# A change to a kernel

A Trainium2 kernel in raw Bass. Each change is traced through the code before it is run; then its result is given, and at the end why.

## The inputs

From the reference program:

~~~python
kernel_name = 'mk_adaln_attn_ffn_d1_seqx_r8_e2ea29'
~~~

The reference program's inputs, by name, type and shape:

~~~text
x: float32 [8, 128, 128]
fside_BxSxS_0: float32 [8, 128, 128]
itok_B_18_1004: int32 [8]
condB_tauraws: float32 [8]
cond_256: float32 [8, 32]
condB_bn2: float32 [8]
cond_1024: float32 [8, 128]
L0_cond_Wq: float32 [128, 128]
L0_cond_bq: float32 [128]
L0_cond_Wk: float32 [128, 128]
L0_cond_bk: float32 [128]
L0_cond_Wv: float32 [128, 128]
L0_cond_bv: float32 [128]
L0_cond_Wo: float32 [128, 128]
L0_cond_bo: float32 [128]
L0_cond_b_prev: float32 [1, 1, 128]
L0_cond_b_self: float32 [1, 1, 128]
L0_attn_wq: float32 [128, 128]
L0_attn_wkv: float32 [256, 128]
L0_attn_wo: float32 [128, 128]
L0_attn_gamma: float32 [128]
L0_attn_beta: float32 [128]
L0_cond2_tau_ctx: float32 []
L0_cond2_Wg: float32 [128, 256]
L0_cond2_bg: float32 [128]
L0_cond2_Wn1: float32 [32, 128]
L0_cond2_bn1: float32 [32]
L0_cond2_Wsoma: float32 [128, 128]
L0_cond2_bsoma: float32 [128]
L0_cond2_Wtemp: float32 [128, 128]
L0_cond2_btemp: float32 [128]
L0_cond2_Wout: float32 [128, 128]
L0_cond2_gamma: float32 [128]
L0_cond2_beta: float32 [128]
L0_ffn_W1: float32 [8, 128, 512]
L0_ffn_b1: float32 [8, 512]
L0_ffn_W2: float32 [8, 512, 128]
L0_ffn_b2: float32 [8, 128]
L0_ffn_Wr: float32 [128, 8]
L0_ffn_br: float32 [8]
~~~

## The kernel

This version passes the check below. Parts that the changes do not touch are left out, as marked.

~~~python
from contextlib import ExitStack
import concourse.bass as bass
from concourse import mybir
ALU = mybir.AluOpType
ACT = mybir.ActivationFunctionType
AX = mybir.AxisListType
F32 = mybir.dt.float32
BF16 = mybir.dt.bfloat16
I32 = mybir.dt.int32
U32 = mybir.dt.uint32
def fused_layer(nc, A, out):
    NB, T, D = A["x"].shape
# ... lines 13 to 16 left out
    HT = HALF * T
    NT = NB * T
# ... lines 19 to 28 left out
    with ctx:
        sb = lambda name, shape, dt=F32: ctx.enter_context(nc.sbuf_tensor("t_" + name, shape, dt))
        sem = lambda name: ctx.enter_context(nc.semaphore(name))
# ... lines 32 to 44 left out
        pos_row = sb("pos_row", [1, T])
# ... lines 46 to 85 left out
        attn = sb("attn", [128, 2, D])
        attnT = sb("attnT", [128, NT])
# ... lines 88 to 95 left out
        pw_sb = sb("pw_sb", [128, 2, T])
# ... lines 97 to 122 left out
        tempT = attnT
# ... lines 124 to 127 left out
        mean_mat = sb("mean_mat", [128, 128])
        b1_raw = sb("b1_raw", [NE * FC, 128])
        b1T = sb("b1T", [128, NE, FC])
        b1_tile = sb("b1_tile", [128, 2, FC])
        br_bc = sb("br_bc", [128, NE])
        b_raw = sb("b_raw", [NE, D])
        b_rest = sb("b_rest", [NE, D])
        b_parts = sb("b_parts", [NE, 3, D], BF16)
        KROWS = 96
        b_rows = sb("b_rows", [128, NE, D], BF16)[0:KROWS]
        lg = sb("lg", [128, NB, NE])
        lgm = sb("lgm", [128, NB])
        em8 = sb("em8", [128, NE])
        cand = sb("cand", [128, NB, NE])
        emin = sb("emin", [128, NB])
        onehotb = sb("onehotb", [128, 2 * NB, NE], BF16)
        gexp = sb("gexp", [128, NB, NE])
        gsum = sb("gsum", [128, NB])
        trib = sb("trib", [128, 128], BF16)
        k128 = sb("k128", [128, NB])
        cmp = sb("cmp", [128, NE, NB])
        tiles_e = sb("tiles_e", [128, NE])
        tri8 = sb("tri8", [128, NE, NE])
        incl = sb("incl", [128, NE])
        excl = sb("excl", [128, NE])
        slotf = sb("slotf", [128, NB])
        slot = sb("slot", [128, NB], U32)
        tile_no = sb("tile_no", [1, TILES])
        tmap_c = sb("tmap_c", [1, TILES, NE])
        tmap_f = sb("tmap_f", [1, TILES])
        tmap = sb("tmap", [1, TILES], I32)
        zsT = sb("zsT", [128, 2, 128])
        empty_row = sb("empty_row", [128, ROW])
        W2_all = sb("W2", [128, NE, FC, D])
        flat = lambda buf, pattern: buf[:].rearrange(pattern)
        q_room = flat(Kv, "p g t -> p (g t)")
        w_room = flat(Qw, "p g t -> p (g t)")
        v_room = flat(v_pad, "p b h e -> p (b h e)")
        vw_room = flat(vw_pad, "p b h e -> p (b h e)")
        p_room = flat(P, "p n t -> p (n t)")
        cut3 = lambda room, at, n, m: room[:, at:at + n * m].rearrange("p (n m) -> p n m", n=n)
        NG = 4
        Gb = q_room[:, 0:NG * ND * D].rearrange("p (k d c) -> p k d c", k=NG, d=ND)
        gateT, h1T, oT = (v_room[:, i * NT:(i + 1) * NT] for i in range(3))
        h1T = h1T[0:NH1]
        o_raw = cut3(v_room, 3 * NT, NB, D)
        zs = cut3(p_room, 0, TILES, ROW)
        W1 = cut3(w_room, 0, NE, FF)
        W2 = W2_all[:]
        Qp = W2_all[:].rearrange("p e k d -> p (e k d)")[:, 0:2 * NT].rearrange("p (a t) -> p a t", a=2)
        k_last = xT[:, 0:HT]
        wgate = cut3(prodT[:], 0, NB, D)
        ys = cut3(vw_room, 0, TILES, D)
        hsT = cut3(vw_room, TILES * D, 2, FF)
        W1_tile = cut3(vw_room, TILES * D + 2 * FF, 2, FF)
        sel = cut3(Kw[:], 0, NB, T)
        xb = x_tok
        b_dram = dram("b_dram", (3, NE, D), BF16)
        z_dram = dram("z_dram", (TILES * 128, ROW))
        ps = [ctx.enter_context(nc.psum_tensor(f"ps{i}", [128, 512], F32)) for i in range(8)]
        NM = 3
        MAX_BANKS, SCORE_BANKS = ps[0:NM], ps[NM:2 * NM]
        ZS_CUTS = (0, 2, 7, TILES)
        zs_part = lambda i: sum(i >= c for c in ZS_CUTS[1:])
        UNITS = G * NB
        TICKS = UNITS // 2
        PD = 2
        GROUPS = (range(0, HALF), range(HALF, NB - 1), range(NB - 1, NB))
        LAG_SCORES, LAG_VALUES = 3, 4
# ... lines 197 to 202 stand in the diff
        TURNS = WINDOW_AT + NB + 2
        FRONT_AT = WINDOW_AT + HALF + 3
        PIECES = (range(0, 2), range(2, HALF), range(HALF, NB))
        piece_of = lambda b: [b in batches for batches in PIECES].index(True)
        order = [("rowsT", 0), ("trS2_0", 6), ("bcols", 0), ("trS2_1", 6), ("q_0", 1), ("trX_0", 7), ("k_0", 3),
                 ("q_1", 5), ("trX_1", 7), ("k_1", 4)]
        order += [("ks_0", 5), ("trS2_2", 6), ("vs_0", 3), ("trX_2", 7), ("ss_0", 5), ("vp_0", 4), ("q_2", 6),
                  ("k_2", 7), ("ks_1", 7), ("vs_1", 7)]
# ... lines 211 to 217 stand in the diff
            order += {7: [("vp_1", 6)], 9: [("ss_1", 7)], 11: [("wT", 6)], 13: [("bo", 7)], 15: [("wF", 6)]}.get(t, [])
            if t == HAND[0]:
                order += [("bw", 2), ("hq_0", 0), ("hk_0", 1), ("hv_0", 2)]
            if t == WINDOW_AT + 1:
                order += [("wO", 6)]
            if t == HAND[1]:
                order += [("hq_1", 6), ("hk_1", 7), ("hv_1", 6)]
            order += {HAND[1] + 2: [("wC1", 7)], HAND[1] + 3: [("wC2", 6)], HAND[1] + 4: [("wR", 7)],
                      FRONT_AT: [("x1T_0", 6)], FRONT_AT + 1: [("ctxT_0", 7), ("gate_0", 6)],
                      FRONT_AT + 2: [("h1_0", 7)]}.get(t, [])
            w = window_batch(t, 1)
            if w is not None:
                order += [(f"wval_{w}", 4 + w % 2)]
            w = window_batch(t, 2)
            if w is not None:
                order += [(f"y_{w}", 4 + w % 2)]
        later = ["mod_0", "x1T_1", "ctxT_1", "h1_1", "mod_1", "gate_1",
                 "tg_0", "o_0", "tg_1", "o_1", "tg_2", "oT_0", "o_2", "oT_1", "lg_0", "lg_1", "rank"]
        order += [(name, 6 + n % 2) for n, name in enumerate(later)]
        order += [("soma_0", 4), ("soma_1", 5)]
        job = {}
        served = [0] * 8
        for name, bank in order:
            job[name] = (bank, served[bank])
            served[bank] += 1
        bank_full = [sem(f"bank_full{i}") for i in range(8)]
        bank_read = [sem(f"bank_read{i}") for i in range(8)]
        bank_of = lambda name: ps[job[name][0]]
        def job_wait_free(eng, name):
            bank, n = job[name]
            if n:
                eng.wait_ge(bank_read[bank], n)
        def job_full(ins, name):
            ins.then_inc(bank_full[job[name][0]], 1)
        def job_wait_full(eng, name):
            eng.wait_ge(bank_full[job[name][0]], job[name][1] + 1)
        def job_read(ins, name):
            ins.then_inc(bank_read[job[name][0]], 1)
        def job_wait_read(eng, name):
            eng.wait_ge(bank_read[job[name][0]], job[name][1] + 1)
        ld_len, ld_wq, ld_wk, ld_wv = sem("ld_len"), sem("ld_wq"), sem("ld_wk"), sem("ld_wv")
        ld_s2 = [sem("ld_s2_0"), sem("ld_s2_1")]
        ld_x = [sem("ld_x_0"), sem("ld_x_1")]
        ld_rows = sem("ld_rows")
        ld_wb, ld_wcr, ld_c, ld_f, ld_brow = sem("ld_wb"), sem("ld_wcr"), sem("ld_c"), sem("ld_f"), sem("ld_brow")
        ld_f2 = sem("ld_f2")
        ld_tau, ld_braw, ld_g1, ld_blend = sem("ld_tau"), sem("ld_braw"), sem("ld_g1"), sem("ld_blend")
        consts_ready, mask_ready, pos_ready = sem("consts_ready"), sem("mask_ready"), sem("pos_ready")
        valid_ready, sel_ready = sem("valid_ready"), sem("sel_ready")
        vpad_zero, vpad_ones = sem("vpad_zero"), sem("vpad_ones")
        colmask_ready, sel_diag = sem("colmask_ready"), sem("sel_diag")
        rden_ready = sem("rden_ready")
        kv_vector, kv_pool, bias_ready = sem("kv_vector"), sem("kv_pool"), sem("bias_ready")
        negm_zero, negm_turned, negm_added = sem("negm_zero"), sem("negm_turned"), sem("negm_added")
        max_full, max_read = sem("max_full"), sem("max_read")
        scores_full, scores_read = sem("scores_full"), sem("scores_read")
        negm_ready, sshift_ready, wself_ready, wv_ready = sem("negm_ready"), sem("sshift_ready"), sem("wself_ready"), sem("wv_ready")
        attn_ready = sem("attn_ready")
        dve_step, pool_step = sem("dve_step"), sem("pool_step")
        qw_vector, qw_pool, qw_scalar = sem("qw_vector"), sem("qw_pool"), sem("qw_scalar")
        vwpad_zero, wo_g_ready = sem("vwpad_zero"), sem("wo_g_ready")
        window_full, window_read = sem("window_full"), sem("window_read")
        shift_ready, z_scaled = sem("shift_ready"), sem("z_scaled")
        stats_ready = sem("stats_ready")
        mv_ready, rstd_ready = sem("mv_ready"), sem("rstd_ready")
        x1_ready, xb_ready = sem("x1_ready"), sem("xb_ready")
        band_ready = sem("band_ready")
        ema_ready, tau_ready, diff_ready, ema_exp = sem("ema_ready"), sem("tau_ready"), sem("diff_ready"), sem("ema_exp")
# ... lines 286 to 306 left out
        piece = lambda buf, p: buf[..., PIECES[p][0] * T:(PIECES[p][-1] + 1) * T]
        tokens_of = lambda batches: slice(batches[0] * T, (batches[-1] + 1) * T)
# ... lines 309 to 369 left out
        def _(pool):
# ... lines 371 to 380 left out
            pool.iota(pos_row[:], pattern=[[1, T]], base=0, channel_multiplier=0,
# ... lines 382 to 420 left out
            def self_values(b):
                pool.wait_ge(wself_ready, b + 1)
                job_wait_read(pool, f"vs_{half_of(b)}")
                if b >= 2:
                    pool.wait_ge(attn_ready, b - 1)
# ... lines 426 to 428 left out
            def between(b):
# ... lines 430 to 460 left out
                if b == 4:
                    pool.wait_ge(ld_g1, 32)
                    job_wait_full(pool, "trX_1")
# ... lines 464 to 502 left out
            job_wait_full(pool, "trS2_1")
            pool.iota(rows[:, :, TOKEN:TOKEN + 1].bitcast(I32), pattern=[[T, NB], [0, 1]], base=0, channel_multiplier=1)\
# ... lines 505 to 553 left out
        def _(pe):
            def transposes(name, src, count):
                job_wait_free(pe, name)
                for i in range(count):
                    m = pe.transpose(bank_of(name)[:, i * 128:(i + 1) * 128], src(i), ident[:])
                job_full(m, name)
# ... lines 560 to 568 left out
            tok = lambda src: lambda b: src[:, b * T:(b + 1) * T]
# ... lines 570 to 575 left out
            def some_batches(name, batches, lhsT, rhs):
                job_wait_free(pe, name)
                for i, b in enumerate(batches):
                    m = pe.matmul(bank_of(name)[:, i * T:(i + 1) * T], lhsT(b), rhs(b), start=True, stop=True)
# ... lines 580 to 596 left out
            def project_q(p):
                job_wait_read(pe, f"trS2_{p}")
                dense(f"q_{p}", wqkv[:, 0, :], piece(s2T, p), len(PIECES[p]) * T)
            def project_k(p):
                job_wait_read(pe, f"trX_{p}")
                dense(f"k_{p}", wqkv[:, 1, :], piece(xT, p), len(PIECES[p]) * T)
# ... lines 603 to 637 left out
            def row_scores(u, a):
                b, s = u // G, strip(u % G)
                m = pe.matmul(MAX_BANKS[u % NM][:, a * 2 * T:(a + 1) * 2 * T].rearrange("p (g t) -> p g t", g=2),
                              Qp[s, a, b * T:(b + 1) * T], Kv[s, 2 * a:2 * a + 2, b * T:(b + 1) * T], start=True, stop=True)
                if a == 1:
                    m.then_inc(max_full, 1)
            def score(u, g):
                b, s = u // G, strip(u % G)
                m = pe.matmul(SCORE_BANKS[u % NM][:, g * T:(g + 1) * T], Kv[s, g, b * T:(b + 1) * T],
                              Qp[s, g // 2, b * T:(b + 1) * T], start=(g == 0), stop=(g == G - 1))
                if g == G - 1:
                    m.then_inc(scores_full, 1)
            def both_scores(t):
                first, second = t < TICKS, 0 <= t - LAG_SCORES < TICKS
# ... lines 652 to 661 left out
            def maxima_turned(b):
# ... lines 663 to 666 left out
                for a in range(2):
                    m = pe.transpose(ps[7 - b % 2][:, (2 + a) * T:(3 + a) * T], negm[:, b % 2, a, :], ident[:])
                m.then_inc(negm_turned, 1)
            def values(t):
# ... lines 671 to 677 left out
                for odd in range(2):
                    for u in (2 * t, 2 * t + 1):
                        j = u % G
                        for g in range(odd, G, 2):
                            c = 2 * (j % 2) + g // 2
                            m = pe.matmul(bank_of(f"val_{b}")[32 * c:32 * c + 32, j // 2 * T:(j // 2 + 1) * T],
                                          v_pad[:, b, G * j + g, :], P[:, u % NP, g * T:(g + 1) * T],
# ... lines 685 to 725 left out
            def project_window(half):
                job_wait_read(pe, f"attnT_{half * HALF + HALF - 1}")
                if half == 0:
                    job_wait_read(pe, "wF")
                dense(f"hq_{half}", wF[:, 0, :], cut(attnT, half), HT)
                dense(f"hk_{half}", wF[:, 1, :], cut(attnT, half), HT)
            def project_window_v(half):
                four_batches(f"hv_{half}", half, tok(attnT), always(wF[:, 2, :]), D)
            def window_scores(w):
# ... lines 735 to 748 left out
                for j in range(G):
                    s = strip(j)
                    pe.matmul(ps[j][:, :].rearrange("p (g t) -> p g t", g=G), Kw[s, w * T:(w + 1) * T],
                              Qw[s, :, w * T:(w + 1) * T], start=True, stop=False)
                for j in range(G):
                    pe.matmul(ps[j][:, :], identb[:], bc_mid(bandb[:], G), start=False, stop=True).then_inc(window_full, 1)
            def window_values(w):
# ... lines 756 to 760 left out
                for j in range(G):
                    for g in range(G):
                        m = pe.matmul(bank_of(name)[32 * g:32 * g + 32, 0:T], vw_pad[:, w, G * j + g, :],
                                      P[:, (G * w + j) % NP, g * T:(g + 1) * T], start=(j == 0), stop=(j == G - 1))
                job_full(m, name)
            def window_out(w):
# ... lines 767 to 772 left out
                pe.matmul(o, attnT[:, w * T:(w + 1) * T], wo[:], start=True, stop=False)
# ... lines 774 to 787 left out
            def context(half):
                if half == 0:
                    pe.wait_ge(ema_ready, 1)
                by_batch(f"ctxT_{half}", half, [lambda b: x1[:, b, :]], [ema[:, 0, :]], T)
            def hidden(half):
                if half == 0:
                    job_wait_read(pe, "wC1")
                    job_wait_read(pe, "wC2")
                job_wait_read(pe, f"x1T_{half}")
                name = f"h1_{half}"
                job_wait_free(pe, name)
                job_full(pe.matmul(bank_of(name)[0:NH1, :], wn1T[:], cut(x1T, half), start=True, stop=True), name)
            def input_gate(half):
                if half == 0:
                    job_wait_read(pe, "wC1")
                job_wait_read(pe, f"ctxT_{half}")
                by_batch(f"gate_{half}", half, [tok(x1T), tok(ctxT)], [wC[:, 0, :], wC[:, 1, :]], D)
            def modulation(half):
                job_wait_read(pe, f"h1_{half}")
                by_batch(f"mod_{half}", half, [tok(h1T)], [wn2T[:]], ND)
            def soma(half):
                job_wait_read(pe, f"y_{NB - 2 + half}")
                dense(f"soma_{half}", wC[:, 2, :], cut(x1T, half), HT)
            def traces(b):
                pe.wait_ge(blend_vector, b + 1)
                pe.wait_ge(blend_pool, b + 1)
                if b == 0:
                    pe.wait_ge(window_read, UNITS)
                group = [b in batches for batches in GROUPS].index(True)
                i = b - GROUPS[group][0]
                for d in range(ND):
                    m = pe.matmul(ps[group][:, i * T:(i + 1) * T], Gb[:, b % NG, d, :],
                                  ema[:, 1 + d, :], start=(d == 0), stop=(d == ND - 1))
                m.then_inc(blend_used, 1)
            def gate_of(group):
                pe.wait_ge(traces_read, group + 1)
                cs = tokens_of(GROUPS[group])
                dense(f"tg_{group}", wC[:, 3, :], tempT[:, cs], cs.stop - cs.start)
            def output_of(group):
                pe.wait_ge(gated_soma_ready, group + 1)
                by_batch(f"o_{group}", None, [tok(gateT)], [wC[:, 4, :]], D, GROUPS[group])
            bias_columns()
            transpose_self(0)
            input_biases()
            transpose_self(1)
            project_q(0)
            transpose_keys(0)
            project_k(0)
            project_q(1)
            transpose_keys(1)
            project_k(1)
            for t in range(TURNS):
                both_scores(t)
                b = norm_batch(t)
                if b is not None:
                    job_wait_read(pe, f"val_{b}")
                    transposes(f"pvtr_{b}", lambda k: pv_sb[:, b % 2, k * 128:(k + 1) * 128], 2)
                if t == 0:
                    project_self_k(0)
                    transpose_self(2)
                if t == 1:
                    project_self_v(0)
                    transpose_keys(2)
                if t == 2:
                    self_scores(0)
                    project_v(0)
                    project_q(2)
                if t == 3:
                    project_k(2)
                if t == 4:
                    project_self_k(1)
                if t == 5:
                    project_self_v(1)
                if 0 <= t - LAG_VALUES < TICKS:
# ... lines 862 to 867 stand in the diff
                    self_scores(1)
                if t == 11:
                    weights_transposed()
                if t == 13:
# ... lines 872 to 880 stand in the diff
                if t == HAND[0]:
                    window_biases()
                    project_window(0)
                    project_window_v(0)
                if t == WINDOW_AT + 1:
                    weights_window_out()
                if t == HAND[1]:
                    project_window(1)
                    project_window_v(1)
                if t == HAND[1] + 2:
                    trace_weights()
                if t == HAND[1] + 3:
                    small_weights()
                if t == HAND[1] + 4:
                    router_job()
                if t == FRONT_AT:
                    transpose_x1(0)
                if t == FRONT_AT + 1:
                    context(0)
                    input_gate(0)
                if t == FRONT_AT + 2:
                    hidden(0)
                w = window_batch(t, 1)
                if w is not None:
                    window_values(w)
                w = window_batch(t, 2)
                if w is not None:
                    window_out(w)
            soma(0)
            modulation(0)
            traces(0)
            transpose_x1(1)
            context(1)
            hidden(1)
            soma(1)
            traces(1)
            modulation(1)
            input_gate(1)
            traces(2)
            for b in range(3, NB):
                traces(b)
                if b == HALF:
                    gate_of(0)
                if b == NB - 2:
                    output_of(0)
                    gate_of(1)
            def transpose_output(half):
                job_wait_read(pe, ("o_0", "o_2")[half])
                transposes(f"oT_{half}", lambda i: o_raw[:, half * HALF + i, :], HALF)
            def router_logits(half):
                job_wait_read(pe, f"oT_{half}")
                by_batch(f"lg_{half}", half, [tok(oT)], [wr_g[:]], NE)
            output_of(1)
            gate_of(2)
            transpose_output(0)
            output_of(2)
            transpose_output(1)
            router_logits(0)
            router_logits(1)
            pe.wait_ge(onehot_ready, 1)
            pe.wait_ge(rank_consts, 1)
            job_wait_free(pe, "rank")
            bank = bank_of("rank")
            oh = onehotb[:].rearrange("p b e -> p (b e)")
            W = NB * NE
            pe.matmul(bank[:, 0:W], trib[:], oh[:, W:2 * W], start=True, stop=False)
            for k in range(1, NB):
                pe.matmul(bank[:, 0:W], onesb[:], oh[:, W - k * NE:2 * W - k * NE], start=False, stop=(k == NB - 1))
# ... lines 949 to 988 left out
        def _(act):
# ... lines 990 to 997 left out
            def evac(name, dst, bias=None, rows=128):
                add = {} if bias is None else {"bias": bias}
                job_wait_full(act, name)
                fn = ACT.Copy if bias is None else ACT.Identity
                job_read(act.activation(dst, bank_of(name)[0:rows, 0:dst.shape[-1]], fn, **add), name)
            def self_values(half):
                name = f"vs_{half}"
                job_wait_full(act, name)
                job_read(act.activation(v_self[:, batches_of(half), :].rearrange("p b (d h) -> p b h d", h=H),
                                        bank_of(name)[:, :].rearrange("p (b h d) -> p b h d", b=HALF, d=DH), ACT.Copy), name)
            def values_masked(half):
                name = f"vp_{half}"
                job_wait_full(act, name)
# ... lines 1011 to 1015 left out
                                           scale=valid[:, b:b + 1])
                job_read(m, name)
            def queries(buf, half, g, done):
                m = act.activation(buf[:, g, half * HT:half * HT + HT], cut(qd, half), ACT.Copy, scale=colmask[:, g:g + 1])
                if done is not None:
                    m.then_inc(done, 1)
            def queries_of(p):
                name = f"q_{p}"
                if p == 0:
                    act.wait_ge(bias_ready, 1)
                job_wait_full(act, name)
                src = bank_of(name)[:, 0:len(PIECES[p]) * T]
                for a in range(2):
                    act.activation(piece(Qp[:, a, :], p), src, ACT.Identity, scale=pairmask[:, a:a + 1], bias=qbias[:, a:a + 1])
                job_read(act.activation(piece(qd, p), src, ACT.Identity, bias=ecols[:, EQ:EQ + 1]), name)
            evac("trS2_0", piece(s2T, 0))
            evac("trS2_1", piece(s2T, 1))
            job_wait_read(act, "bcols")
            queries_of(0)
            queries_of(1)
            def weights_of(u):
                act.wait_ge(scores_full, u + 1)
                act.activation(P[:, u % NP, :], SCORE_BANKS[u % NM][:, :], ACT.Exp, scale=SCALE).then_inc(scores_read, 1)
            def values_evac(b):
                if b >= 2:
                    job_wait_full(act, f"pvtr_{b - 2}")
                job_wait_full(act, f"val_{b}")
                job_read(act.copy(pv_sb[:, b % 2, :], bank_of(f"val_{b}")[:, 0:2 * T]), f"val_{b}")
            def window_weights(w):
                for j in range(G):
                    act.wait_ge(window_full, G * w + j + 1)
                    if w >= 2 and j == 0:
                        job_wait_full(act, f"wval_{w - 2}")
                    act.activation(P[:, (G * w + j) % NP, :], ps[j][:, :], ACT.Sigmoid, scale=SCALE).then_inc(window_read, 1)
            def window_projections(half):
                if half == 0:
                    job_wait_read(act, "bw")
                evac(f"hq_{half}", cut(qd, half), ecols[:, EWQ:EWQ + 1])
                evac(f"hk_{half}", cut(Kw, half), ecols[:, EWK:EWK + 1])
                job_wait_read(act, f"hq_{half}")
                queries(Qw, half, G - 2, qw_scalar)
            def gelu(name, buf, rows, bias, half):
                job_wait_full(act, name)
                job_read(act.activation(cut(buf, half), bank_of(name)[0:rows, :], ACT.Gelu,
                                        bias=cols[0:rows, bias:bias + 1]), name)
            def gate_sigmoid(half):
                bs = batches_of(half)
                job_wait_read(act, f"gate_{half}")
                act.activation(wgate[:, bs, :], wgate[:, bs, :], ACT.Sigmoid).then_inc(gate_sig, 1)
            def mod_sigmoid(half):
                bs = batches_of(half)
                job_wait_read(act, f"mod_{half}")
                act.activation(mod[:, bs, :], mod[:, bs, :], ACT.Sigmoid).then_inc(mod_sig, 1)
            EMA_AT = LAG_SCORES + 3
            for t in range(TURNS):
                if t == 0:
                    evac("trS2_2", piece(s2T, 2))
                    act.wait_ge(tau_abs, 1)
                    act.activation(tau2[:], tau2[:], ACT.Exp, scale=-1.0).then_inc(tau_exp, 1)
                    act.wait_ge(tau_exp, 1)
                    act.activation(tau2[:], tau2[:], ACT.Ln, bias=1.0).then_inc(tau_exp, 1)
                if t == 1:
                    self_values(0)
                if t == 2:
                    act.wait_ge(valid_ready, 1)
                    values_masked(0)
                    queries_of(2)
                if t == 3:
                    evac("k_2", k_last)
# ... lines 1085 to 1090 stand in the diff
                    values_masked(1)
                b = evac_batch(t)
                if b is not None:
                    values_evac(b)
                if t == EMA_AT:
                    act.wait_ge(tau_ready, 1)
                    act.wait_ge(diff_ready, 1)
                d = t - EMA_AT
                if 0 <= d <= ND:
                    m = act.activation(ema[:, d, :], diff[:], ACT.Exp, scale=tau2[:, d:d + 1])
                    if d == ND:
                        m.then_inc(ema_exp, 1)
                if t == EMA_AT + 4:
                    act.wait_ge(blend_sub, 1)
                    act.activation(blend[:], blend[:], ACT.Exp).then_inc(blend_exp, 1)
                if t >= 2 and t % 2 == 0 and t // 2 - 1 < NB:
                    b = t // 2 - 1
                    act.wait_ge(sshift_ready, b + 1)
# ... lines 1109 to 1118 stand in the diff
                if t == HAND[0]:
                    window_projections(0)
                if t == HAND[1]:
                    window_projections(1)
                if t == FRONT_AT:
                    act.wait_ge(ld_c, 16 * 11)
                    evac("x1T_0", cut(x1T, 0))
                if t == FRONT_AT + 1:
                    evac("ctxT_0", cut(ctxT, 0))
            gate_sigmoid(0)
            gelu("h1_0", h1T, NH1, BN1, 0)
            mod_sigmoid(0)
            evac("x1T_1", cut(x1T, 1))
            evac("ctxT_1", cut(ctxT, 1))
            gelu("h1_1", h1T, NH1, BN1, 1)
            gelu("soma_0", somaT, 128, BSOMA, 0)
            gelu("soma_1", somaT, 128, BSOMA, 1)
            mod_sigmoid(1)
            gate_sigmoid(1)
            def evac_traces(group):
                act.wait_ge(blend_used, GROUPS[group][-1] + 1)
                cs = tokens_of(GROUPS[group])
                act.copy(tempT[:, cs], ps[group][:, 0:cs.stop - cs.start]).then_inc(traces_read, 1)
            def output_gate(group):
                name = f"tg_{group}"
                cs = tokens_of(GROUPS[group])
                job_wait_full(act, name)
                job_read(act.activation(gateT[:, cs], bank_of(name)[:, 0:cs.stop - cs.start], ACT.Sigmoid,
                                        bias=cols[:, BTEMP:BTEMP + 1]), name)
            def evac_output(group):
                name = f"o_{group}"
                batches = GROUPS[group]
                job_wait_full(act, name)
                job_read(act.copy(o_raw[:, batches[0]:batches[-1] + 1, :].rearrange("p b c -> p (b c)"),
                                  bank_of(name)[:, 0:len(batches) * D]), name)
            evac_traces(0)
            output_gate(0)
            evac_traces(1)
            evac_output(0)
            output_gate(1)
            evac_traces(2)
            evac_output(1)
            output_gate(2)
            evac("oT_0", cut(oT, 0))
            evac_output(2)
            def scale_z(half):
                act.wait_ge(shift_ready, half + 1)
                for b in range(half * HALF, half * HALF + HALF):
                    m = act.activation(z[:, b, :], o_raw[:, b, :], ACT.Identity, scale=rstd[:, b:b + 1],
                                       bias=zshift[:, b:b + 1])
                m.then_inc(z_scaled, 1)
            evac("oT_1", cut(oT, 1))
            scale_z(0)
            scale_z(1)
            act.wait_ge(lgm_sub, 1)
            act.activation(gexp[:], gexp[:], ACT.Exp).then_inc(gexp_ready, 1)
            for n in range(TILES):
                act.wait_ge(h_full, n + 1)
                if n >= 2:
                    act.wait_ge(y_full, n - 1)
                for c in range(FC):
                    cs = slice(c * 128, (c + 1) * 128)
                    m = act.activation(hsT[:, n % 2, cs], ps[n % 2][:, cs], ACT.Gelu, bias=b1_tile[:, n % 2, c:c + 1])
                m.then_inc(h_read, 1)
        @block.vector
        def _(dve):
            counts = {}
            def link(ins, s=dve_step):
# ... lines 1187 to 1189 left out
            def link_job(ins, name):
                job_read(ins, name)
                job_wait_read(dve, name)
            def evac_transposes(name, dst):
                job_wait_full(dve, name)
                job_read(dve.tensor_copy(dst, bank_of(name)[:, 0:dst.shape[-1]]), name)
# ... lines 1196 to 1214 left out
            job_wait_full(dve, "rowsT")
            job_read(dve.tensor_copy(cols[:, 0:NROWS], bank_of("rowsT")[:, 0:NROWS]), "rowsT")
# ... lines 1217 to 1222 left out
            job_wait_full(dve, "bcols")
            dve.tensor_tensor(ecols[:, EQ:EK + 1], bank_of("bcols")[:, EQ:EK + 1], cols[:, BQ:BK + 1], ALU.add)
            job_read(dve.tensor_tensor(ecols[:, ES:ES + 1], bank_of("bcols")[:, ES:ES + 1], cols[:, BK:BK + 1], ALU.add), "bcols")
# ... lines 1226 to 1231 left out
            def keys_of(p):
                name = f"k_{p}"
                job_wait_full(dve, name)
                for g in range(G):
                    m = dve.tensor_scalar(piece(Kv[:, g, :], p), bank_of(name)[:, 0:len(PIECES[p]) * T], colmask[:, g:g + 1],
                                          kbias[:, g:g + 1], ALU.mult, ALU.add)
                job_read(m, name)
# ... lines 1239 to 1246 left out
            def self_products(half):
                name = f"ks_{half}"
                job_wait_full(dve, name)
                job_wait_read(dve, f"q_{half + 1}")
                job_read(dve.scalar_tensor_tensor(cut(prodT, half), bank_of(name)[:, :], ecols[:, ES:ES + 1], cut(qd, half),
                                                  ALU.add, ALU.mult), name)
            def self_sums(half):
                name = f"ss_{half}"
                job_wait_full(dve, name)
                job_read(dve.tensor_scalar(nself[:, batches_of(half), :].rearrange("p b h -> p (b h)"),
                                           bank_of(name)[:, 0:HALF * H], -1.0, None, ALU.mult), name)
            def row_max(t):
                dve.wait_ge(max_full, 2 * t + 2)
                for u in (2 * t, 2 * t + 1):
                    b, j = u // G, u % G
                    dve.tensor_reduce(mx[:, b, G * j:G * j + G], MAX_BANKS[u % NM][:, :].rearrange("p (g t) -> p g t", g=G),
                                      AX.X, ALU.max).then_inc(max_read, 1)
# ... lines 1264 to 1284 left out
            def maxima_added(b):
                dve.wait_ge(negm_turned, b + 1)
                q = Qp[:, :, b * T:(b + 1) * T]
                dve.tensor_tensor(q, q, ps[7 - b % 2][:, 2 * T:4 * T].rearrange("p (a t) -> p a t", a=2), ALU.add)\
                    .then_inc(negm_added, 1)
            def normalise(b):
                name = f"pvtr_{b}"
# ... lines 1292 to 1296 left out
                job_wait_full(dve, name)
# ... lines 1298 to 1301 left out
                dve.tensor_tensor(dh(attn[:, k, :]), dh(wv[:, k, :]), bc_mid(rden[:, k, :], DH), ALU.mult).then_inc(attn_ready, 1)
# ... lines 1303 to 1306 left out
            def weights_in():
                job_wait_full(dve, "wT")
# ... lines 1309 to 1314 left out
                job_read(dve.tensor_copy(woT0[:], bank[:, 384:512]), "wT")
            def output_biases():
                job_wait_full(dve, "bo")
                bank = bank_of("bo")
                dve.tensor_tensor(bo_bc[:], bank[:, 0:D], bo_bc[:], ALU.add)
                job_read(dve.tensor_tensor(ecols[:, EO:EO + 1], bank[:, D:D + 1], cols[:, BO:BO + 1], ALU.add), "bo")
            def weights_product():
                job_wait_full(dve, "wF")
                job_read(dve.tensor_copy(wF[:].rearrange("p a c -> p (a c)"), bank_of("wF")[:, 0:3 * D]), "wF")
            def window_biases():
                job_wait_full(dve, "bw")
                bank = bank_of("bw")
                dve.tensor_copy(bvw_bc[:], bank[:, 0:D])
                job_read(dve.tensor_copy(ecols[:, EWQ:EWK + 1], bank[:, D:D + 2]), "bw")
            def window_v(half):
                name = f"hv_{half}"
                job_wait_full(dve, name)
                dve.wait_ge(vwpad_zero, half + 1)
                if half == 0:
                    job_wait_read(dve, "bw")
                bs = batches_of(half)
                src = bank_of(name)[:, :].rearrange("p (b h d) -> p b h d", b=HALF, d=DH)
                added = bvw_bc[:].rearrange("p (h d) -> p h d", d=DH)
                for j in range(G):
                    hs = slice(G * j, G * j + G)
                    m = dve.tensor_tensor(vw_pad[:, bs, hs, DH * j:DH * j + DH], src[:, :, hs, :],
                                          added[:, hs, :].unsqueeze(1).broadcast_to([128, HALF, G, DH]), ALU.add)
                job_read(m, name)
            def window_evac(w):
                name = f"wval_{w}"
                job_wait_full(dve, name)
                if w >= 2:
                    job_wait_full(dve, f"y_{w - 2}")
                job_read(dve.tensor_copy(pw_sb[:, w % 2, :], bank_of(name)[:, 0:T]), name)
            def statistics(src, b, n):
                dve.bn_stats(stats[:, b, :], src).then_inc(stats_ready, 1)
                dve.wait_ge(stats_ready, n + 1)
                dve.bn_aggr(mv[:, b, :], stats[:, b, :]).then_inc(mv_ready, 1)
            def residual(b):
                name = f"y_{b}"
                job_wait_full(dve, name)
                link_job(dve.tensor_tensor(x1[:, b, :], bank_of(name)[:, 0:D], bo_bc[:], ALU.add), name)
                statistics(x1[:, b, :], b, b)
            def add_norm(b):
                if b == 0:
                    dve.wait_ge(ld_g1, 32)
                    dve.wait_ge(xb_ready, 1)
                dve.wait_ge(rstd_ready, b + 1)
                link(dve.scalar_tensor_tensor(x1[:, b, :], x1[:, b, :], mv[:, b, 0:1], gamma1[:], ALU.subtract, ALU.mult))
                dve.scalar_tensor_tensor(x1[:, b, :], x1[:, b, :], rstd[:, b:b + 1], xb[:, b, :], ALU.mult, ALU.add)\
                    .then_inc(x1_ready, 1)
            def gate_sums(half):
                name = f"gate_{half}"
                bs = batches_of(half)
                job_wait_full(dve, name)
                job_read(dve.tensor_tensor(wgate[:, bs, :], bank_of(name)[:, :].rearrange("p (b c) -> p b c", b=HALF),
                                           bc_mid(bg_bc[:], HALF), ALU.add), name)
            def mod_sums(half):
                bs = batches_of(half)
                name = f"mod_{half}"
                job_wait_full(dve, name)
                job_read(dve.tensor_tensor(mod[:, bs, :], bank_of(name)[:, 0:HALF * ND].rearrange("p (b c) -> p b c", b=HALF),
                                           bc_mid(bn2_bc[:], HALF), ALU.add), name)
            def gated_inputs(half):
                bs = batches_of(half)
                dve.wait_ge(gate_sig, half + 1)
                dve.tensor_tensor(wgate[:, bs, :], wgate[:, bs, :], x1[:, bs, :], ALU.mult).then_inc(gated_ready, 1)
            def modulate(half):
                bs = batches_of(half)
                dve.wait_ge(mod_sig, half + 1)
                dve.tensor_scalar(mod[:, bs, :], mod[:, bs, :], 0.5, None, ALU.add).then_inc(mod_ready, 1)
            def blended(b):
                if b % HALF == 0:
                    dve.wait_ge(gated_ready, half_of(b) + 1)
                    dve.wait_ge(mod_ready, half_of(b) + 1)
                if b >= NG:
                    dve.wait_ge(blend_used, b - NG + 1)
                for d in range(ND - PD):
                    m = dve.scalar_tensor_tensor(Gb[:, b % NG, d, :], wgate[:, b, :], mod[:, b, d:d + 1],
                                                 blend[:, d, :], ALU.mult, ALU.mult)
                m.then_inc(blend_vector, 1)
            def gated_soma(group):
                cs = tokens_of(GROUPS[group])
                job_wait_read(dve, f"tg_{group}")
# ... lines 1399 to 1409 stand in the diff
                    select_token_0(2)
                if t == 1:
                    self_products(0)
                    evac_transposes("trX_2", piece(xT, 2))
                if t == 2:
                    self_sums(0)
                    shift(0)
                    shift(1)
                if t == 4:
                    job_wait_read(dve, "k_2")
                    for g in range(G - 2):
                        m = dve.tensor_scalar(piece(Kv[:, g, :], 2), k_last, colmask[:, g:g + 1], kbias[:, g:g + 1], ALU.mult, ALU.add)
                    m.then_inc(kv_vector, 1)
                    dve.wait_ge(tau_exp, 2)
                    link(dve.scalar_tensor_tensor(tau2[:], tau[:], -1.0, tau2[:], ALU.mult, ALU.subtract), tau_ready)
                if t == 5:
                    self_products(1)
                if t == 7:
                    dve.wait_ge(ld_blend, 16)
                    dve.tensor_reduce(bl_small[:], blend[:].rearrange("p d c -> p c d"), AX.X, ALU.max).then_inc(blend_max, 1)
                if t == 9:
                    self_sums(1)
                    shift(8)
                if t == 11:
                    weights_in()
                if t == 13:
                    output_biases()
                if t == 15:
                    weights_product()
                if 2 <= t < TICKS and t != 8:
                    shift(t)
                if t >= 2 and t % 2 == 0 and t // 2 <= NB:
                    maxima_added(t // 2 - 1)
                if t == HAND[0]:
                    window_biases()
                    queries(Qw, lambda a: cut(a, 0), "hq_0", range(G - 2), qw_vector)
                    window_v(0)
                if t == HAND[0] + 1:
                    dve.wait_ge(ld_c, 16 * 11)
                    dve.tensor_scalar(wr_g[:], wr[:], gb2[:, 0:1], None, ALU.mult).then_inc(wrg_ready, 1)
                    dve.wait_ge(blend_sum, 1)
                    dve.reciprocal(bl_small[:], bl_small[:]).then_inc(blend_inv, 1)
                if t == WINDOW_AT + 1:
                    job_wait_full(dve, "wO")
                    job_read(dve.tensor_copy(woT[:], bank_of("wO")[:, 0:D]), "wO")
                if t == HAND[1]:
                    queries(Qw, lambda a: cut(a, 1), "hq_1", range(G - 2), qw_vector)
                    window_v(1)
                if t == HAND[1] + 2:
                    job_wait_full(dve, "wC1")
                    job_read(dve.tensor_copy(wC[:, 0:4, :].rearrange("p g c -> p (g c)"), bank_of("wC1")[:, :]), "wC1")
                if t == HAND[1] + 3:
                    job_wait_full(dve, "wC2")
                    bank = bank_of("wC2")
                    dve.tensor_copy(wC[:, 4, :], bank[:, 0:128])
                    dve.tensor_copy(wn1T[:], bank[:, 128:128 + NH1])
                    dve.tensor_copy(wn2T[:], bank[0:NH1, 160:160 + ND])
                    job_read(dve.tensor_copy(b1T[:].rearrange("p e c -> p (e c)"), bank[:, 256:256 + NE * FC]), "wC2")
                if t == HAND[1] + 4:
                    job_wait_full(dve, "wR")
                    dve.tensor_tensor(br_bc[:], bank_of("wR")[:, NE:2 * NE], br_bc[:], ALU.add)
                    job_read(dve.tensor_tensor(wr_g[:], wr_g[:], bank_of("wR")[:, 0:NE], ALU.subtract), "wR")
                if t == FRONT_AT + 1:
                    gate_sums(0)
                w = window_batch(t, 1)
                if w is not None:
                    window_evac(w)
                w = window_batch(t, 2)
                if w is not None:
                    residual(w)
                w = window_batch(t, 3)
                if w is not None:
# ... lines 1482 to 1505 left out
            for half in range(2):
# ... lines 1507 to 1511 left out
                job_wait_full(dve, name)
# ... lines 1513 to 1523 left out
            job_wait_full(dve, "rank")
# ... lines 1525 to 1578 left out
~~~

## The check

Each version is built for the chip and then run in the instruction-level simulator with its race detector on. The run must end, and the outputs must be finite and agree with the reference within bounds. A version can fail by a data race, a semaphore race, a deadlock, NaN or inf, wrong values, a read of memory that it has not written, or a refusal by the build. The simulator fills memory that was never written with NaN and refuses most reads of bytes that still belong to an earlier tile.

## Change 1, to the kernel above

~~~diff
--- before.py
+++ after.py
@@ -197,6 +197,7 @@
         batch_at = lambda t, lag: (t - lag) // 2 if (t - lag) % 2 == 0 and 0 <= t - lag < TICKS else None
         evac_batch = lambda t: batch_at(t, LAG_VALUES + 1)
         norm_batch = lambda t: batch_at(t, LAG_VALUES + 2)
+        turned_batch = lambda t: NB - 1 if norm_batch(t) == NB - 1 else norm_batch(t - 1) if norm_batch(t - 1) != NB - 1 else None
         HAND = (TICKS, TICKS + LAG_VALUES)
         WINDOW_AT = TICKS + 2
         window_batch = lambda t, lag: t - WINDOW_AT - lag if 0 <= t - WINDOW_AT - lag < NB else None
@@ -211,7 +212,10 @@
         for t in range(TURNS):
             b = norm_batch(t)
             if b is not None:
-                order += [(f"pvtr_{b}", 6 + b % 2), (f"attnT_{b}", 6 + b % 2)]
+                order += [(f"pvtr_{b}", 6 + b % 2)]
+            b = turned_batch(t)
+            if b is not None:
+                order += [(f"attnT_{b}", 6 + b % 2)]
             b = batch_at(t, LAG_VALUES)
             if b is not None:
                 order += [(f"val_{b}", 6 + b % 2)]
@@ -862,6 +866,10 @@
                     values(t - LAG_VALUES)
                 if t >= 2 and t % 2 == 0 and t // 2 <= NB:
                     maxima_turned(t // 2 - 1)
+                b = turned_batch(t)
+                if b is not None:
+                    pe.wait_ge(attn_ready, b + 1)
+                    transposes(f"attnT_{b}", lambda k: attn[:, b % 2, :], 1)
                 if t == 7:
                     project_v(1)
                 if t == 9:
@@ -872,9 +880,6 @@
                     output_biases()
                 if t == 15:
                     weights_product()
-                if b is not None:
-                    pe.wait_ge(attn_ready, b + 1)
-                    transposes(f"attnT_{b}", lambda k: attn[:, b % 2, :], 1)
                 w = window_batch(t, 0)
                 if w is not None:
                     window_scores(w)
@@ -1085,6 +1090,10 @@
                 if 0 <= t - LAG_SCORES < TICKS:
                     weights_of(2 * (t - LAG_SCORES))
                     weights_of(2 * (t - LAG_SCORES) + 1)
+                b = turned_batch(t)
+                if b is not None:
+                    job_wait_full(act, f"attnT_{b}")
+                    job_read(act.copy(attnT[:, b * T:(b + 1) * T], bank_of(f"attnT_{b}")[:, 0:T]), f"attnT_{b}")
                 if t == 5:
                     self_values(1)
                 if t == 7:
@@ -1109,10 +1118,6 @@
                     if b == 0:
                         act.wait_ge(valid_ready, 2)
                     act.activation(w_self[:, b, :], sshift[:, b, :], ACT.Exp, scale=self_scale[:, b:b + 1]).then_inc(wself_ready, 1)
-                b = norm_batch(t)
-                if b is not None:
-                    job_wait_full(act, f"attnT_{b}")
-                    job_read(act.copy(attnT[:, b * T:(b + 1) * T], bank_of(f"attnT_{b}")[:, 0:T]), f"attnT_{b}")
                 w = window_batch(t, 0)
                 if w is not None:
                     window_weights(w)
@@ -1399,11 +1404,11 @@
                 job_wait_read(dve, f"soma_{half_of(GROUPS[group][0])}")
                 dve.tensor_tensor(gateT[:, cs], gateT[:, cs], somaT[:, cs], ALU.mult).then_inc(gated_soma_ready, 1)
             for t in range(TURNS):
+                if t < TICKS:
+                    row_max(t)
                 b = norm_batch(t)
                 if b is not None:
                     normalise(b)
-                if t < TICKS:
-                    row_max(t)
                 if t == 0:
                     decays()
                     dve.wait_ge(sel_diag, 2)
~~~

### Trace

1. Hunks in order.
   - A new `turned_batch`.
   - In `order`, `attnT_b` moves from the `norm_batch` tick to the `turned_batch` tick (banks 6/7).
   - PE: the `attn_ready` wait and `attnT` transpose move to just after `maxima_turned`.
   - ACT: the `attnT` copy moves to just after `weights_of`, and its old block goes.
   - DVE: `row_max(t)` now precedes `normalise(b)`.

2. Ticks. The four-way loops and HALF groups fit NB=8, G=4, T=128, so UNITS=32, TICKS=16, HAND=(16,20), TURNS=28. `norm_batch` gives t=6→0, 8→1, …, 20→7. `turned_batch` gives 7→0, 9→1, …, 19→6, then 20→7 by its first arm. At t=21 `norm_batch(20)` is 7, so the result is None. Each batch is turned exactly once.

3. Does the job numbering still match PE's issue order?
   - Bank 6, ticks 6 to 8: `pvtr_0`, then `attnT_0` and `vp_1` (t=7), then `val_2` (t=8). PE issues the transpose before `project_v(1)`, so this agrees.
   - Bank 7: `pvtr_1` (8), `attnT_1` and `ss_1` (9), `val_3` (10).
   - Middle: `attnT_4` precedes `wF` at t=15.
   - End: `attnT_6` precedes `wO` at t=19. At t=20 the order is `pvtr_7`, `attnT_7`, `hk_1` on bank 7.
   - `val_{b+1}` lies on the other bank, so every per-bank sequence equals the old one and the counts hold.

4. Can the later transpose land inside an open accumulation? `val_b` is open at ticks 2b+4 and 2b+5. `attnT_{b-2}`, same bank, is issued at 2b+3, and `val_b` waits for its read through the bank count. At t=7 the open group is `val_1` on bank 7, while `attnT_0` is on bank 6. The transpose's clearing of written-bits touches only its own bank, so no partial sum is lost.

5. Bank collisions with the maxima columns.
   - `maxima_turned(b)` writes `ps[7 - b % 2]` at t=2b+2, after PE has started `val_{b-1}` there. That start waited for the earlier reads of the bank. For b=3 (t=8, bank 6), `val_2` follows ACT's reads of `attnT_0` and `vp_1`.
   - DVE then reads that bank in `maxima_added(b)`. The new transpose at 2b+3 uses the other bank, whose maxima DVE read last for b-1. The score waits are in left-out lines, but that job also follows `pvtr_{b-2}` and its read.

6. Is `attn[:, b % 2, :]` overwritten too soon? `normalise(2)` rewrites slot 0 at t=10 and `attnT_0` reads it at t=7. `normalise` contains `job_wait_full(dve, name)` for `pvtr_2`, on bank 6 and issued by PE after `attnT_0`. The Trainium skill says matmuls complete in program order, so the count proves the old read is over. The new transpose itself waits `attn_ready >= b+1`.

7. Which orderings did the moved wait provide for others? At t=16 the old wait for `attn_ready` 6 also proved `row_max(15)` finished, since `normalise(5)` came after it on DVE. Then `bw`, `hq_0` and `hk_0` write banks 2, 0 and 1, the former MAX banks, whose job counts say nothing about `max_read`. Now no attn wait stands at t=16. However, `maxima_turned(7)` at t=16 precedes `project_window(0)`. It transposes `negm` for batch 7, a value derived from units 28 to 31, so it must follow both reductions. Its wait is in left-out lines 663-666; the data dependence requires it. DVE's reads of banks 0, 1 and 2 therefore precede those writes.

8. The consumers of `attnT`. `project_window(0)` waits `attnT_3`, now copied at t=13. `project_window(1)` at t=20 waits `attnT_7`, which ACT copies in the same tick. `attnT_6`, on bank 6 at t=19, comes earlier in ACT's FIFO, and `hq_1` on bank 6 also waits past `attnT_6` and `wO`. All four batches are covered.

9. Deadlock? At t=6 DVE runs `row_max(6)`, needing PE's `both_scores(6)`, then `normalise(0)`, needing `pvtr_0`, which follows those scores in PE order anyway. PE at t=7 waits `normalise(0)`, already behind it on DVE. ACT at t=7 runs `weights_of(8)` and `weights_of(9)` first, then waits `attnT_0`; PE reaches that after `values(3)`, which needs only earlier ACT weights. At t=20: `val_7` was evacuated at 19, then `pvtr_7`, `normalise(7)`, `attnT_7`, copy, `hq_1`. No loop forms.

10. Names. `b` is reassigned on PE and ACT, but every later use sets it again or belonged to the removed block. The lambda runs at once. On DVE `row_max` has its own `b`. Operands are the old ones, so legality is unchanged.

11. Weighing. Nothing found breaks. The riskiest spot is the reuse of MAX banks at t=16, closed by `maxima_turned(7)` standing before `project_window(0)`; its printed transpose of `negm` needs all maxima. The residual risk is an ordering in the left-out waits that leaned on the old position. The forecast is a pass.

Verdict before the run: it passes the check (chance of passing: 90 in 100).

### Result

The version passed the check.

## Why change 1 passed

A near version deadlocked:

~~~text
DeadlockException: Deadlock detected!
simulate(): machine quiescent with 23 timeline(s) still parked — deadlock:
  Core 0: ACT waits for PE, PE waits for ACT.
  Core 0: ACT is stuck at I-2479 (EventSemaphore, just before kernel.py:1020): bank_full6 (Sem106) is 7 and must be >= 8. PE I-681 (Matmult, kernel.py:571) would add 1, but comes 3 instructions after I-678, where PE is stuck; 26 more instructions would add to it.
  Core 0: PE is stuck at I-678 (Matmult, kernel.py:571): bank_read6 (Sem114) is 6 and must be >= 7. ACT I-2487 (Activation, kernel.py:1020) would add 1, but comes 8 instructions after I-2479, where ACT is stuck; 27 more instructions would add to it.
[cut]
~~~

From that version to this one:

~~~diff
--- before.py
+++ after.py
@@ -198,5 +198,5 @@
         evac_batch = lambda t: batch_at(t, LAG_VALUES + 1)
         norm_batch = lambda t: batch_at(t, LAG_VALUES + 2)
-        turned_batch = lambda t: norm_batch(t) if norm_batch(t) == NB - 1 else batch_at(t, LAG_VALUES + 3)
+        turned_batch = lambda t: NB - 1 if norm_batch(t) == NB - 1 else norm_batch(t - 1) if norm_batch(t - 1) != NB - 1 else None
         HAND = (TICKS, TICKS + LAG_VALUES)
         WINDOW_AT = TICKS + 2
@@ -1091,4 +1091,8 @@
                     weights_of(2 * (t - LAG_SCORES))
                     weights_of(2 * (t - LAG_SCORES) + 1)
+                b = turned_batch(t)
+                if b is not None:
+                    job_wait_full(act, f"attnT_{b}")
+                    job_read(act.copy(attnT[:, b * T:(b + 1) * T], bank_of(f"attnT_{b}")[:, 0:T]), f"attnT_{b}")
                 if t == 5:
                     self_values(1)
@@ -1115,8 +1119,4 @@
                         act.wait_ge(valid_ready, 2)
                     act.activation(w_self[:, b, :], sshift[:, b, :], ACT.Exp, scale=self_scale[:, b:b + 1]).then_inc(wself_ready, 1)
-                b = turned_batch(t)
-                if b is not None:
-                    job_wait_full(act, f"attnT_{b}")
-                    job_read(act.copy(attnT[:, b * T:(b + 1) * T], bank_of(f"attnT_{b}")[:, 0:T]), f"attnT_{b}")
                 w = window_batch(t, 0)
                 if w is not None:
~~~

The tightest place is tick 7 on bank 6. `served` numbers that bank trS2_0, trS2_1, trS2_2, q_2, val_0, pvtr_0, attnT_0, vp_1, that is 0 to 7. PE issues the `attnT_0` transpose and then `project_v(1)`, whose bank use must wait for `bank_read6` >= 7, the read of `attnT_0`. ACT makes that read. In this version its `act.copy(attnT[...` stands directly after `weights_of`, before `values_masked(1)`, so the read is posted before ACT waits for `vp_1`.

The near version left the copy after the `w_self` activation, below `values_masked(1)`. The message shows the resulting cycle: ACT waits for `bank_full6` >= 8 (vp_1) at 7, while PE waits for `bank_read6` >= 7 at 6, and the missing read comes later on ACT. Names follow from the job numbers. The deciding rule comes from the code: jobs on one bank must be read in `order`, and an engine that reads two of them must take them in that sequence. The Trainium skill calls the ScalarE queue strict FIFO, so ACT cannot skip ahead.

Before the change, ACT copied `attnT_0` at tick 6, ahead of tick 7.

The near `turned_batch` also gave 7 at both t=20 and t=21; its effect alone was not run. The new lambda gives None at t=21.

On a chip. No chip run of this version is shown, and a pass in the simulator leaves that open.

The trace in hindsight. The forecast was right. Its support was steps 3 and 9, yet neither reached the tightest point. Step 3 placed `attnT_0` before `vp_1` for PE; step 9 declared "No loop forms" after checking ACT at t=7 only against `weights_of`, without comparing the copy with `values_masked(1)`. The conclusion was true, the coverage incomplete. Step 11 named the MAX banks as riskiest, while the near run broke on bank 6. Step 2 did exclude a second `attnT_7` at t=21. Steps 5 and 7 rested on left-out waits, in the scores and in `maxima_turned`; step 2 took NB=8, G=4 and T=128 from context. The pass settles those doubts for the simulator only.

To carry over. When a PSUM bank's producer and its evacuation move to another tick, list on the evacuating engine every other job of that bank in that tick, and check that it reads them in the order the producer issues them.
